# A change to a kernel

A Trainium2 kernel in Tile for eight cores. Each change is traced through the code before it is run; then its result is given, and at the end why.

## The inputs

From the reference program:

~~~python
kernel_name = 'mk_adaln_d1_jaxref_r8_700f6c'
~~~

The reference program's inputs, by name, type and shape, before any split over the cores:

~~~text
L0_attn_hidden_states: bfloat16 [4, 1024, 128]
L0_attn_Wqkv: bfloat16 [384, 128]
L0_attn_bqkv: bfloat16 [384]
L0_attn_Wd: bfloat16 [128, 128]
L0_attn_bd: bfloat16 [128]
L0_ffn_Wq: bfloat16 [512, 128]
L0_ffn_keys: bfloat16 [4, 128, 2, 64]
L0_ffn_down_embed: bfloat16 [2048, 128]
L0_ffn_up_embed: bfloat16 [2048, 128]
L0_ffn_Wg: bfloat16 [512, 128]
L0_ffn_Wu: bfloat16 [512, 128]
L0_ffn_Wd: bfloat16 [128, 512]
L0_c: bfloat16 [4, 128]
L0_wmod: bfloat16 [128, 768]
~~~

## The kernel

This version passes the check below. Parts that the changes do not touch are left out, as marked.

~~~python
import math
import numpy as np
import ml_dtypes
import concourse.bass as bass
import concourse.tile as tile
from concourse import mybir
from concourse.kernels.custom_comms.mesh import tile_mesh_allgather_device, tile_mesh_alltoall_device
BF = mybir.dt.bfloat16
F32 = mybir.dt.float32
U32 = mybir.dt.uint32
Alu = mybir.AluOpType
Act = mybir.ActivationFunctionType
AX = mybir.AxisListType
GRP = [list(range(8))]
# ... lines 15 to 17 left out
def _consts():
# ... lines 19 to 21 left out
    def put(name, arr):
        nonlocal pos
        a = np.zeros((128, arr.shape[1]), np.float32)
        a[: arr.shape[0]] = arr
        cols[name] = (pos, arr.shape[1])
        parts.append(a)
        pos += arr.shape[1]
    put("ident", np.eye(128))
    loc = np.arange(128) % 32
    put("maskL", (np.arange(32)[None] < loc[:, None]).astype(np.float32))
    put("bones", np.repeat(np.eye(4), 32, 0))
    put("eye32", (np.arange(32)[None] == loc[:, None]).astype(np.float32))
    put("iota", np.tile(np.arange(128, dtype=np.float32)[None], (128, 1)))
    put("oneB", np.stack([(np.arange(128) // 32 == b) for b in range(4)]).astype(np.float32))
    c14 = np.zeros((128, 4))
    c14[14::32, 2:4] = 1.0
    put("c14", c14)
    nq = np.zeros((128, 32))
    nk = np.zeros((128, 32))
    for hh in range(4):
        for f in (0, 1, 2, 3, 4, 5, 6, 7, 12, 13):
            nq[32 * hh + f, hh] = 1
        for f in (0, 1, 2, 3, 4, 5, 6, 7, 8, 9):
            nk[32 * hh + f, hh] = 1
    put("nq", nq)
    put("nk", nk)
    put("cmask", np.where(np.arange(128)[None] > np.arange(128)[:, None], -1e30, 0.0))
    t = np.arange(1024, dtype=np.float32)
    C, S = np.cos(t), np.sin(t)
    Tq = np.zeros((128, 1024))
    Tk = np.zeros((128, 1024))
    sc = 8.0 ** -0.5
    for hh in range(4):
        o = 32 * hh
        Tq[o : o + 2] = C
        Tq[o + 2 : o + 8] = 1
        Tq[o + 8 : o + 10] = C
# ... lines 59 to 62 left out
        Tk[o : o + 2] = C
# ... lines 64 to 66 left out
        Tk[o + 10 : o + 12] = C
# ... lines 68 to 72 left out
    cb = np.concatenate(parts, 1)
    qf = list(range(8)) + [0, 1, 1, 0, 1, 0]
    kf = list(range(8)) + [1, 0, 0, 1, 1, 0]
    arr = np.zeros((2, 128, 576), np.float32)
    for half in range(2):
        for g in range(2):
            for hh in range(4):
                head = half * 8 + hh * 2 + g
                for f in range(14):
                    arr[half, head * 8 + qf[f], g * 128 + hh * 32 + f] = 1
                    arr[half, head * 8 + kf[f], 256 + g * 128 + hh * 32 + f] = 1
# ... lines 84 to 87 left out
def kernel(tc, ins, outs):
# ... lines 89 to 98 left out
    def mm(o, l, r, start=True, stop=True, **k):
        return nc.tensor.matmul(o, l, r, start=start, stop=stop, skip_group_check=True, **k)
    sp_cm = tc.sbuf_pool(name="main", bufs=1)
# ... lines 102 to 112 left out
    rla = tc.sbuf_pool(name="rolla", bufs=2)
    ra = rla.__enter__()
    rl = tc.sbuf_pool(name="roll", bufs=2)
    rp = rl.__enter__()
    x_sb = rp.tile([128, 8, 128], BF, name="x_sb", tag="SW")
    xn = rp.tile([128, 8, 128], BF, name="xn", tag="SW")
    down_n = rp.tile([128, 16, 128], BF, name="down_n", tag="Q", bufs=1)
    stg = rp.tile([128, 32, 128], BF, name="stg", tag="Y", bufs=1)
    wq_n, keys_n, wg_n, wu_n, wdf_n = (stg[:, 4 * k : 4 * k + 4, :] for k in range(5))
    up_n = sp.tile([128, 16, 128], BF, name="up_n")
    def C(name, rows=128, a=0, n=None):
        p, w = CC[name]
        return cb[0:rows, p + a : p + a + (w if n is None else n)]
# ... lines 126 to 147 left out
    nc.sync.dma_start(out=wdf_n, in_=ins["L0_ffn_Wd"].rearrange("d (n k) -> d n k", k=128))
    ident = C("ident")
    iota = C("iota")
    hT = sp.tile([128, 1024], BF, name="hT")
    QF = [sp.tile([128, 1024], BF, name=f"QF{g}") for g in range(2)]
    KF = [sp.tile([128, 1024], BF, name=f"KF{g}") for g in range(2)]
    AV = [sp.tile([128, 64], BF, name=f"AV{i}") for i in range(8)]
    Ep = sp.tile([128, 4, 8, 2, 32], BF, name="Ep")
    dInit = sp.tile([128, 8, 72], BF, name="dInit")
    ones = sp.tile([128, 1], BF, name="ones")
    nc.vector.memset(ones[:], 1.0)
    ones1 = sp.tile([1, 128], BF, name="ones1")
    nc.vector.memset(ones1[:], 1.0)
    nhalf = sp.tile([128, 8], F32, name="nhalf")
    nc.gpsimd.memset(nhalf[:], -0.5)
    send = [sp.tile([64, 8, 32], BF, name=f"send{t}") for t in range(4)]
    recv = [sp.tile([64, 8, 32], BF, name=f"recv{t}") for t in range(4)]
    modv = sp.tile([128, 2], F32, name="modv")
    MOD = sp.tile([128, 512], F32, name="MOD")
    wdT = sp.tile([64, 2, 128], BF, name="wdT")
    BIAS = sp.tile([128, 128], F32, name="BIAS")
    fl3 = lambda t: t.rearrange("p a b -> p (a b)")
    def silu_small(dst, src, shape, tagn):
        th = sp.tile(shape, F32, name="th" + tagn)
        nc.scalar.activation(th[:], src, Act.Tanh, scale=0.5)
        nc.vector.tensor_scalar(th[:], th[:], 1.0, 0.5, Alu.add, Alu.mult)
# ... lines 174 to 180 stand in the diff
        return pp.tile(list(shape), dt, name=nm, tag="TF")
    def TU(nm="TU", shape=(128, 8, 32), dt=F32):
        return pp.tile(list(shape), dt, name=nm, tag="TU")
    def RAt(nm="RA", shape=(128, 128), dt=F32):
        return pp.tile(list(shape), dt, name=nm, tag="RA")
    def Wt(nm="w", shape=(128, 512), dt=F32):
        tag = "w"
        if not state["att"]:
            state["n"] += 1
            tag = ("w", "TF", "TU", "RA")[state["n"] % 4]
        return pp.tile(list(shape), dt, name=nm, tag=tag)
    scown = sp.tile([128, 1], BF, name="scown")
    st = sp.tile([128, 8, 6], F32, name="st")
    mv = sp.tile([128, 8, 2], F32, name="mv")
    rstd = sp.tile([128, 8], F32, name="rstd")
    WA = sp.tile([128, 576], BF, name="WA")
    BA = sp.tile([128, 4], F32, name="BA")
    prod = sp.tile([128, 2, 512], BF, name="prod")
# ... lines 199 to 204 stand in the diff
            nc.vector.bn_stats(st[:, n, :], x_sb[:, n, :])
        for n in ns:
            nc.vector.bn_aggr(mv[:, n, :], st[:, n, :])
        r = slice(c * 4, c * 4 + 4)
        nc.vector.tensor_scalar(rstd[:, r], mv[:, r, 1], 1e-5, None, Alu.add)
        gate["pool"] = nc.gpsimd.tensor_tensor(rstd[:, r], rstd[:, r], nhalf[:, r], Alu.pow)
    stats(0)
    silu_small(scown[:], cown[:], [128, 1], "a")
    mps = TU("mps", (128, 2))
    mm(mps[:, 0:1], wmod[:, 0:128], scown[:])
    mm(mps[:, 1:2], wmod[:, 128:256], scown[:], start=False)
    nc.vector.tensor_copy(modv[:, 0:1], mps[:, 0:1])
    nc.vector.tensor_scalar(modv[:, 1:2], mps[:, 1:2], 1.0, None, Alu.add)
    wps = Wt("wps")
    mm(wps[:, 0:256], wqkv[:, 0, :], arr[:, 0:256])
    mm(wps[:, 256:512], wqkv[:, 1, :], arr[:, 256:512], start=False)
    nc.scalar.copy(WA[:, 0:512], wps[:])
    wps2 = Wt("wps2")
    mm(wps2[:, 0:64], wqkv[:, 2, :], arr[:, 512:576])
    nc.scalar.copy(WA[:, 512:576], wps2[:, 0:64])
    bps = RAt("bps")
    for o in range(4):
        mm(bps[:, o : o + 1], arr[:, o * 128 : o * 128 + 128], bqkv[:, o // 2 : o // 2 + 1], start=(o == 0))
    nc.vector.tensor_tensor(BA[:], bps[:, 0:4], C("c14"), Alu.add)
    stats(1)
    def lnorm(c):
        tp = (TF, TU)[c]("tp", (128, 512), BF)
        for n in range(c * 4, c * 4 + 4):
            gate["dve"] = nc.vector.tensor_scalar(xn[:, n, :], x_sb[:, n, :], mv[:, n, 0:1], rstd[:, n : n + 1], Alu.subtract, Alu.mult)
            gate["pe"] = nc.tensor.transpose(tp[:, (n % 4) * 128 : (n % 4) * 128 + 128], xn[:, n, :], ident)
# ... lines 235 to 260 stand in the diff
            nc.vector.tensor_tensor(prod[:, g, :], QF[g][:, cs], KF[g][:, cs], Alu.mult)
            for i in range(4):
                k = i * 128
# ... lines 264 to 269 stand in the diff
            dE[:, r, :].unsqueeze(3).to_broadcast([128, 4, 8, 8]),
            Alu.mult,
        )
# ... lines 273 to 289 stand in the diff
        mm(row[0:1, :], nmb[:], ident)
        rs = sp.tile([1, 128], F32, name="nrs")
        nc.vector.tensor_copy(rs[:], row[0:1, :])
        pr = sp.tile([1, 64], F32, name="npr")
        nc.vector.tensor_tensor(pr[:], rs[:, 0:64], rs[:, 64:128], Alu.mult)
        pm1 = sp.tile([1, 1], F32, name="npm")
        nc.vector.reduce_max(pm1[:], pr[:], axis=AX.X)
        fl = sp.tile([1, 1], mybir.dt.int32, name="nfl")
        nc.vector.tensor_scalar(fl[:], pm1[:], 1000000.0, None, Alu.min)
        rv = nc.values_load(fl[0:1, 0:1], engines=[mybir.EngineType.PE, mybir.EngineType.DVE], min_val=0, max_val=1000000)
        with tc.If(rv > 5625):
            mt = [rp.tile([128, 128], BF, name=f"mt{g}", tag="SW") for g in range(2)]
            for g in range(2):
                nc.vector.memset(mt[g][:], 0.0)
            t2 = rp.tile([128, 128], F32, name="gt", tag="XB", bufs=1)
            m2 = sp.tile([128, 2], F32, name="m2")
            for i in range(8):
                qs = slice(i * 128, i * 128 + 128)
                for g in range(2):
                    for hh in range(4):
                        r = slice(32 * hh, 32 * hh + NF)
                        s_ = S4("sg")
                        sv = s_[:, 0:2, :].rearrange("p a b -> p (a b)")
                        n = (i + 1) * 128
                        for a in range(0, n, 512):
                            w = min(512, n - a)
                            mm(sv[:, a : a + w], QF[g][r, qs], KF[g][r, a : a + w])
                        nc.vector.tensor_tensor(t2[:], sv[:, n - 128 : n], C("cmask"), Alu.add)
                        nc.vector.reduce_max(m2[:, 0:1], t2[:], axis=AX.X)
                        if i:
                            nc.vector.reduce_max(m2[:, 1:2], sv[:, 0 : n - 128], axis=AX.X)
                            nc.vector.tensor_tensor(m2[:, 0:1], m2[:, 0:1], m2[:, 1:2], Alu.max)
                        nc.vector.tensor_scalar(mt[g][:, 32 * hh + 14 : 32 * hh + 15], m2[:, 0:1], -1.0, None, Alu.mult)
                    mp = RAt("mp")
                    mm(mp[:], mt[g][:], ident)
                    nc.vector.tensor_tensor(QF[g][:, qs], QF[g][:, qs], mp[:], Alu.add)
    def packed(c):
        ep = S4("ep")
        for i in range(4):
            for g in range(2):
                for hh in range(4):
                    r = slice(32 * hh, 32 * hh + NF)
                    for s in range(4):
# ... lines 333 to 338 stand in the diff
            )
            epv = Ep[:, hp * 2 : hp * 2 + 2, c * 4 : c * 4 + 4]
            nc.gpsimd.tensor_scalar(epv, epv, 1e38, None, Alu.min)
        yield 1
    ETs, TPs, done = {}, {}, set()
    def scores(i):
        ETs[i] = ET = ra.tile([128, i + 1, 8, 128], BF, name=f"ET{i}", tag=f"ET{i % 4}", bufs=1)
        qs = slice(i * 128, i * 128 + 128)
        for j0 in range(0, i + 1, 4):
            nj = min(4, i + 1 - j0)
            for g in range(2):
                s4 = S4("s_")
                for jj in range(nj):
                    for hh in range(4):
# ... lines 353 to 363 stand in the diff
            yield 1
        ET = ETs[i]
        PT = (TF, TU)[i % 2]
        EpL = ra.tile([128, 4, 2, 32], BF, name="EpL")
        nc.gpsimd.tensor_tensor(
            EpL[:], Ep[:, :, i, :, :], C("maskL").unsqueeze(1).to_broadcast([128, 8, 32]).rearrange("p (a b) d -> p a b d", a=4), Alu.mult
        )
        dZ = ra.tile([128, 8], F32, name="dZ")
        nc.vector.reduce_sum(dZ[:], EpL[:].rearrange("p a b d -> p (a b) d"), axis=AX.X)
        nc.gpsimd.tensor_tensor(dInit[:, i, 64:72], dZ[:], dE[:, i, :], Alu.add)
        Z = PT("Z", (128, 8))
        mm(Z[:], ident, dInit[:, i, 64:72])
        for j in range(i):
            for h in range(8):
                mm(Z[:, h : h + 1], ET[:, j, h, :], ones[:, 0:1], start=False)
# ... lines 379 to 419 stand in the diff
                mm(RA[:, h * 8 : h * 8 + 8], ET[:, j, h, :], AV[j][:, h * 8 : h * 8 + 8], start=False)
        for s in range(4):
            r = slice(32 * s, 32 * s + 32)
            if s:
                for h in range(8):
                    mm(RA[r, h * 8 : h * 8 + 8], ET[0 : 32 * s, i, h, 32 * s : 32 * s + 32], AV[i][0 : 32 * s, h * 8 : h * 8 + 8], start=False)
            R = ra.tile([128, 64], BF, name="R")
            nc.vector.tensor_tensor(
                R[r, :].rearrange("p (h c) -> p h c", c=8),
                RA[r, 0:64].rearrange("p (h c) -> p h c", c=8),
                Zi[r, :].unsqueeze(2).to_broadcast([32, 8, 8]),
                Alu.mult,
            )
            yield 1
            for h in range(8):
# ... lines 435 to 443 stand in the diff
        for _ in g:
            pass
    keysT = sp.tile([128, 4, 128], BF, name="keysT")
    downT = sp.tile([128, 16, 128], BF, name="downT")
    wgT = sp.tile([128, 4, 128], BF, name="wgT")
    wuT = sp.tile([128, 4, 128], BF, name="wuT")
    wdfT = sp.tile([128, 4, 128], BF, name="wdfT")
    wdfull = sp.tile([128, 128], BF, name="wdfull")
    Wc = sp.tile([128, 1024], BF, name="Wc")
    bvb = sp.tile([128, 128], BF, name="bvb")
# ... lines 454 to 459 stand in the diff
        scr = sp.tile([4, 128], F32, name="scr")
        nc.vector.tensor_copy(sc3[:, 0, :], sc4[:])
        nc.vector.tensor_tensor(scr[:], sc4[:], sc3[:, 0, :], Alu.subtract)
        nc.vector.tensor_copy(sc3[:, 1, :], scr[:])
        nc.vector.tensor_tensor(scr[:], scr[:], sc3[:, 1, :], Alu.subtract)
        nc.vector.tensor_copy(sc3[:, 2, :], scr[:])
        tq = Wt("tq", (128, 3, 4), BF)
        for n in range(3):
            nc.tensor.transpose(tq[:, n, :], sc3[:, n, :], ident[0:4, 0:4])
# ... lines 469 to 474 stand in the diff
            for n in range(3):
# ... lines 476 to 481 stand in the diff
        for src, dst in ((256, 0), (640, 384)):
            nc.scalar.activation(mabs[:], mods[:, src : src + 128], Act.Abs)
            nc.gpsimd.tensor_scalar(sgn[:], mods[:, src : src + 128], 0.0, 2.0, Alu.is_ge, Alu.mult)
            nc.gpsimd.tensor_scalar(sgn[:], sgn[:], -1.0, None, Alu.add)
            nc.gpsimd.tensor_scalar(mabs[:], mabs[:], 0.25, None, Alu.max)
            nc.gpsimd.tensor_tensor(mexp[:, dst : dst + 128], sgn[:], mabs[:], Alu.mult)
# ... lines 488 to 499 stand in the diff
                nc.tensor.transpose(t1[:, n * 128 : n * 128 + 128], sr, ident)
            nc.scalar.copy(dst, t1[:, 0 : len(srcs) * 128])
# ... lines 502 to 515 stand in the diff
        nc.tensor.transpose(t1[0:64, 256:384], wd_n[:, 64:128], ident)
# ... lines 517 to 522 stand in the diff
                r = slice(64 * p, 64 * p + 64)
# ... lines 524 to 529 stand in the diff
        mm(bp[:, 0:128], ones1[:], bd[:], start=False)
# ... lines 531 to 550 stand in the diff
        nc.vector.bn_stats(st2[:], xo[:])
# ... lines 552 to 680 stand in the diff
                G.rearrange("p (q a x) -> p q a x", a=4, x=16),
# ... lines 682 to 695 stand in the diff
        tile_mesh_allgather_device(tc, every[:], ob[:], "R p f -> S p R f", replica_groups=GRP)
        for b in range(4):
            nc.sync.dma_start(out=out[b, 256 * t : 256 * t + 256, :].rearrange("(r u) d -> u r d", u=32), in_=every[32 * b : 32 * b + 32, :, :])
        yield 1
    class Lane:
        def __init__(self, gens):
            self.q, self.w = list(gens), 0
        def step(self):
            if self.w > 1:
                self.w -= 1
                return
            while self.q:
                try:
                    self.w = next(self.q[0])
                    return
                except StopIteration:
                    self.q.pop(0)
        def finish(self):
            while self.q:
                self.w = 0
                self.step()
    def early():
        yield from packed(1)
        yield from scores(1)
        yield from scores(2)
# ... lines 721 to 738 stand in the diff
            tl[1].step()
            sl[0].step()
            sl[1].step()
        for i in range(8):
            if i + 3 < 8:
                sl[0].q.append(scores(i + 3))
                tl[(i + 3) % 2].q.append(tphase(i + 3))
            for _ in chain(i):
                tl[0].step()
                tl[1].step()
                sl[0].step()
                sl[1].step()
                for l in back:
                    l.step()
            while i + 1 < 8 and i + 1 not in TPs:
                tl[0].step()
                tl[1].step()
                sl[0].step()
                sl[1].step()
            if i in (1, 3, 5):
                if i == 1:
                    sl[1].finish()
                lane = Lane([ffn(i // 2)])
                lane.w = 4
                back.append(lane)
    state["att"] = False
    for l in back:
        l.finish()
    run(ffn(3))
    for cm in (pcm, rl, rla, sp_cm):
        cm.__exit__(None, None, None)
~~~

## The check

Each version is built for the chip and then run in the instruction-level simulator with its race detector on. The run must end, and the outputs must be finite and agree with the reference within bounds. A version can fail by a data race, a semaphore race, a deadlock, NaN or inf, wrong values, a read of memory that it has not written, or a refusal by the build. The simulator fills memory that was never written with NaN and refuses most reads of bytes that still belong to an earlier tile. Tile gives a tile its slot at its first write; tiles of one tag take their slots in the order in which the code first writes them, while other ready work may be reordered; a deadlock over slots is found when the kernel is built.

## Change 1, to the kernel above

~~~diff
--- before.py
+++ after.py
@@ -174,7 +174,7 @@
         nc.vector.tensor_tensor(dst, th[:], src, Alu.mult)
     pcm = tc.psum_pool(name="ps", bufs=1)
     pp = pcm.__enter__()
-    state = {"att": True, "n": 0}
+    state = {"att": True, "n": 0, "busy": False}
     def S4(nm="S"):
         return pp.tile([128, 4, 512], F32, name=nm, tag="S")
     def TF(nm="TF", shape=(128, 8, 64), dt=F32):
@@ -199,6 +199,7 @@
     dE = sp.tile([128, 8, 8], F32, name="dE")
     Vs = sp.tile([128, 64, 8], F32, name="Vs")
     gate = {}
+    sqs = []
     def stats(c):
         ns = range(c * 4, c * 4 + 4)
         for n in ns:
@@ -235,26 +236,40 @@
         gate["act"] = nc.scalar.activation(hT[:, c * 512 : c * 512 + 512], tp[:], Act.Identity, bias=modv[:, 0:1], scale=modv[:, 1:2])
     def feats(c):
         cs = slice(c * 512, c * 512 + 512)
-        fps = S4("fp")
+        fps = S4("fp") if c == 0 else None
+        alt = (TF, TU, RAt, Wt)
+        sq4 = rp.tile([128, 4, 512], BF, name="sq4", tag=("XB", "SW")[c], bufs=1 + c)
         for g in range(2):
             for a, (F, T) in enumerate(((QF, "Tq"), (KF, "Tk"))):
                 o = a * 2 + g
-                if o != 0:
-                    yield 1
-                fp = fps[:, o, :]
+                fp = fps[:, o, :] if c == 0 else alt[o]("fp", (128, 512))[:]
                 mm(fp, WA[:, o * 128 : o * 128 + 128], hT[:, cs])
                 if a == 0:
                     nc.vector.scalar_tensor_tensor(F[g][:, cs], fp, BA[:, o : o + 1], C(T)[:, cs], Alu.add, Alu.mult)
                 else:
-                    fa = rp.tile([128, 512], BF, name="fa")
+                    fa = rp.tile([128, 512], BF, name="fa", bufs=3)
                     nc.scalar.activation(fa[:], fp, Act.Identity, bias=BA[:, o : o + 1])
                     nc.vector.tensor_tensor(F[g][:, cs], fa[:], C(T)[:, cs], Alu.mult)
+                k = a * 2 + g
+                sq = sq4[:, k, :]
+                if a == 0:
+                    nc.scalar.activation(sq, F[g][:, cs], Act.Square)
+                else:
+                    nc.vector.tensor_tensor(sq, F[g][:, cs], F[g][:, cs], Alu.mult)
+                sqs.append((k, c, sq))
     def diagv(c):
+        while state["busy"]:
+            yield 1
+        state["busy"] = True
         vp = Wt("vp", (128, 4, 64))
         for n in range(4):
             mm(vp[:, n, :], hT[:, (c * 4 + n) * 128 : (c * 4 + n) * 128 + 128], WA[:, 512:576], start=(n == 0))
         nc.scalar.copy(fl3(Vs[:, c * 32 : c * 32 + 32, :]), fl3(vp[:]))
-        yield 1
+        state["busy"] = False
+        yield 1
+        while state["busy"]:
+            yield 1
+        state["busy"] = True
         dg = Wt("dg", (128, 32))
         for g in range(2):
             cs = slice(c * 512, c * 512 + 512)
@@ -264,6 +279,7 @@
                 mm(dg[:, i * 8 + g : i * 8 + 8 : 2], prod[:, g, k : k + 128], C("bones"), start=(g == 0 and i == 0))
         r = slice(c * 4, c * 4 + 4)
         nc.scalar.activation(fl3(dE[:, r, :]), dg[:], Act.Exp)
+        state["busy"] = False
         nc.vector.tensor_tensor(
             dInit[:, r, 0:64].rearrange("p i (h c) -> p i h c", c=8),
             Vs[:, c * 32 : c * 32 + 32, :].rearrange("p (i h) c -> p i h c", i=4),
@@ -273,17 +289,11 @@
         yield 1
     def guard():
         nm = sp.tile([128, 2], F32, name="nm")
-        nps = [TF("np0", (128, 512)), TU("np1", (128, 512))]
-        for k, src in enumerate((QF[0], QF[1], KF[0], KF[1])):
-            sq = rp.tile([128, 1024], BF, name="sq", tag="SW")
-            if k % 2:
-                nc.scalar.activation(sq[:], src[:], Act.Square)
-            else:
-                nc.vector.tensor_tensor(sq[:], src[:], src[:], Alu.mult)
-            for c in range(2):
-                mm(nps[c][32 * k : 32 * k + 32, :], C("nq" if k < 2 else "nk"), sq[:, c * 512 : c * 512 + 512])
+        np_ = S4("np")
+        for k, c, sq in sqs:
+            mm(np_[32 * k : 32 * k + 32, c, :], C("nq" if k < 2 else "nk"), sq)
         for c in range(2):
-            nc.vector.tensor_reduce(nm[:, c : c + 1], nps[c][:], axis=AX.X, op=Alu.max)
+            nc.vector.tensor_reduce(nm[:, c : c + 1], np_[:, c, :], axis=AX.X, op=Alu.max)
         nmb = sp.tile([128, 1], BF, name="nmb")
         nc.vector.tensor_tensor(nmb[:], nm[:, 0:1], nm[:, 1:2], Alu.max)
         row = RAt("nrow")
@@ -333,6 +343,7 @@
                         sl = slice((c * 4 + i) * 128 + 32 * s, (c * 4 + i) * 128 + 32 * s + 32)
                         o = (i * 2 + g) * 32
                         mm(ep[32 * s : 32 * s + 32, hh, o : o + 32], QF[g][r, sl], KF[g][r, sl], start=(i == 0 and g == 0))
+        yield 1
         for hp in range(2):
             nc.scalar.activation(
                 Ep[:, hp * 2 : hp * 2 + 2, c * 4 : c * 4 + 4].rearrange("p h b c d -> p h (b c d)"), ep[:, hp * 2 : hp * 2 + 2, 0:256], Act.Exp
@@ -353,11 +364,14 @@
                         r = slice(32 * hh, 32 * hh + NF)
                         js = slice((j0 + jj) * 128, (j0 + jj) * 128 + 128)
                         mm(s4[:, hh, jj * 128 : jj * 128 + 128], KF[g][r, js], QF[g][r, qs], start=(jj == 0))
+                yield 1
                 for hh in range(4):
                     nc.scalar.activation(
                         ET[:, j0 : j0 + nj, hh * 2 + g, :], s4[:, hh, 0 : nj * 128].rearrange("p (j q) -> p j q", q=128), Act.Exp
                     )
-                yield 1 if nj < 3 else 3
+                    if hh == 1 and nj > 2:
+                        yield 1
+                yield 1
         done.add(i)
     def tphase(i):
         while i not in done:
@@ -379,41 +393,57 @@
         for s in range(1, 4):
             for h in range(8):
                 mm(Z[32 * s : 32 * s + 32, h : h + 1], ET[0 : 32 * s, i, h, 32 * s : 32 * s + 32], ones[0 : 32 * s, 0:1], start=False)
-        yield 2
+        yield 1
         Zi = ra.tile([128, 8], F32, name="Zi", bufs=4)
         nc.vector.reciprocal(Zi[:], Z[:])
         F = ra.tile([128, 8, 32], BF, name="F0")
         FT = ra.tile([128, 8, 32], BF, name="FT0")
         nc.gpsimd.tensor_tensor(F[:], EpL[:].rearrange("p a b d -> p (a b) d"), Zi[:].unsqueeze(2).to_broadcast([128, 8, 32]), Alu.mult)
+        yield 1
         nc.vector.transpose(fl3(FT[:]), fl3(F[:]))
         FTT = ra.tile([128, 8, 64], BF, name="FTT1")
         nc.gpsimd.tensor_tensor(FTT[:, :, 32:64], FT[:], C("eye32").unsqueeze(1).to_broadcast([128, 8, 32]), Alu.add)
+        yield 2
         NT, cur = FT, F
         for k in range(1, 6):
-            lo, hi = (0 if k < 5 else 32), (32 if k == 1 else 64)
             pa = PT("pa", (128, 8, 64))
             for h in range(8):
                 for s in range(4):
                     r = slice(32 * s, 32 * s + 32)
-                    rhs = NT[r, h, :] if k == 1 else FTT[r, h, lo:hi]
-                    mm(pa[r, h, lo:hi], cur[r, h, :], rhs, start=(h == 0))
+                    if k == 1:
+                        mm(pa[r, h, 0:32], cur[r, h, :], NT[r, h, :], start=(h == 0))
+                        mm(pa[r, h, 32:64], NT[r, h, :], cur[r, h, :], start=False)
+                    elif k < 4:
+                        mm(pa[r, h, :], cur[r, h, :], FTT[r, h, :], start=(h == 0))
+                    else:
+                        mm(pa[r, h, 32:64], cur[r, h, :], FTT[r, h, 32:64], start=(h == 0))
+                        if k == 4:
+                            mm(pa[r, h, 0:32], FTT[r, h, 0:32], cur[r, h, :], start=False)
+            yield 1
             if k == 5:
                 TT = ra.tile([128, 8, 32], BF, name="T5", bufs=4)
                 nc.vector.tensor_tensor(TT[:], pa[:, :, 32:64], FTT[:, :, 32:64], Alu.add)
                 break
             new = ra.tile([128, 8, 64], BF, name=f"FTT{k + 1}") if k > 1 else FTT
             nxt = ra.tile([128, 8, 32], BF, name=f"F{k}")
-            nc.scalar.copy(new[:, :, 0:32], pa[:, :, 0:32])
-            nc.vector.transpose(nxt[:], new[:, :, 0:32])
-            if k > 1:
+            if k == 4:
+                nc.scalar.copy(nxt[:], pa[:, :, 0:32])
+            else:
+                nc.scalar.copy(new[:, :, 0:32], pa[:, :, 0:32])
+            if k == 1:
+                nc.scalar.copy(nxt[:], pa[:, :, 32:64])
+            else:
                 nc.vector.tensor_tensor(new[:, :, 32:64], pa[:, :, 32:64], FTT[:, :, 32:64], Alu.add)
+            yield 1
+            if k in (2, 3):
+                nc.vector.transpose(nxt[:], new[:, :, 0:32])
+                yield 1
             FTT, cur = new, nxt
-            yield 2
         TPs[i] = TT, Zi
         yield 1
     def chain(i):
         ET, (TT, Zi) = ETs[i], TPs[i]
-        RA = RAt("RA", (128, 128))
+        RA = RAt("RA", (128, 256))
         mm(RA[:, 0:64], ident, dInit[:, i, 0:64])
         for j in range(i):
             for h in range(8):
@@ -435,9 +465,8 @@
                 mm(RA[r, 64 + h * 8 : 72 + h * 8], TT[r, h, :], R[r, h * 8 : h * 8 + 8], start=(h == 0))
             nc.vector.tensor_copy(AV[i][r, :], RA[r, 64:128])
             yield 1
-        at = Wt("at")
-        mm(at[0:64, 0:128], AV[i][:], ident)
-        nc.vector.tensor_copy(fl3(send[i // 2][:, (i % 2) * 4 : (i % 2) * 4 + 4, :]), at[0:64, 0:128])
+        mm(RA[0:64, 128:256], AV[i][:], ident)
+        nc.vector.tensor_copy(fl3(send[i // 2][:, (i % 2) * 4 : (i % 2) * 4 + 4, :]), RA[0:64, 128:256])
         if i % 2 == 1:
             tile_mesh_alltoall_device(tc, recv[i // 2][:], send[i // 2][:], replica_groups=GRP)
     def run(g):
@@ -454,6 +483,8 @@
     xb = sp.tile([128, 4, 128], F32, name="xb")
     gaT, sbT, cbT, gbT = (MOD[:, k * 128 : k * 128 + 128] for k in range(4))
     def prep():
+        while state["busy"]:
+            yield 1
         sc4 = sp.tile([4, 128], F32, name="sc4")
         silu_small(sc4[:], call[:], [4, 128], "b")
         sc3 = sp.tile([4, 3, 128], BF, name="sc3")
@@ -469,6 +500,8 @@
         scT = sp.tile([128, 3, 4], BF, name="scT")
         nc.vector.tensor_copy(scT[:], tq[:])
         yield 1
+        while state["busy"]:
+            yield 1
         mods = sp.tile([4, 768], F32, name="mods")
         for c, (lo, hi) in enumerate(((0, 512), (512, 768))):
             m4 = Wt("m4")
@@ -476,6 +509,8 @@
                 mm(m4[0:4, 0 : hi - lo], scT[:, n, :], wmod[:, lo:hi], start=(n == 0), stop=(n == 2))
             nc.scalar.copy(mods[:, lo:hi], m4[0:4, 0 : hi - lo])
             yield 1
+            while state["busy"]:
+                yield 1
         mexp = sp.tile([4, 512], F32, name="mexp")
         mabs = sp.tile([4, 128], F32, name="mabs")
         sgn = sp.tile([4, 128], F32, name="sgn")
@@ -488,12 +523,16 @@
         nc.gpsimd.tensor_copy(mexp[:, 128:256], mods[:, 384:512])
         nc.gpsimd.tensor_scalar(mexp[:, 256:384], mods[:, 512:640], 1.0, None, Alu.add)
         yield 3
+        while state["busy"]:
+            yield 1
         oneB = sp.tile([4, 128], F32, name="oneB")
         nc.gpsimd.tensor_copy(oneB[:], C("oneB", 4))
         me = Wt("me")
         mm(me[:], oneB[:], mexp[:])
         nc.scalar.copy(MOD[:], me[:])
         yield 1
+        while state["busy"]:
+            yield 1
         def tgrp(dst, srcs):
             t1 = Wt("t1", (128, 1024), BF)
             for n, sr in enumerate(srcs):
@@ -502,14 +541,24 @@
         for a in range(4):
             tgrp(fl3(downT[:, a * 4 : a * 4 + 4, :]), [down_n[:, a * 4 + n, :] for n in range(4)])
             yield 1
+            while state["busy"]:
+                yield 1
         tgrp(fl3(keysT[:]), [keys_n[:, n, :] for n in range(4)])
         yield 1
+        while state["busy"]:
+            yield 1
         tgrp(fl3(wgT[:]), [wg_n[:, n, :] for n in range(4)])
         yield 1
+        while state["busy"]:
+            yield 1
         tgrp(fl3(wuT[:]), [wu_n[:, n, :] for n in range(4)])
         yield 1
+        while state["busy"]:
+            yield 1
         tgrp(fl3(wdfT[:]), [wdf_n[:, n, :] for n in range(4)])
         yield 1
+        while state["busy"]:
+            yield 1
         t1 = Wt("t1", (128, 1024), BF)
         nc.tensor.transpose(t1[:, 0:128], wd_n[:], ident)
         nc.tensor.transpose(t1[0:64, 128:256], wd_n[:, 0:64], ident)
@@ -517,6 +566,8 @@
         nc.scalar.copy(wdfull[:], t1[:, 0:128])
         nc.scalar.copy(fl3(wdT[:]), t1[0:64, 128:384])
         yield 1
+        while state["busy"]:
+            yield 1
         for p in range(2):
             wcp = Wt("wcp")
             for h in range(4):
@@ -524,6 +575,8 @@
                 mm(wcp[:, h * 128 : h * 128 + 128], wq_n[r, h, :], keysT[r, h, :], start=(h == 0))
             nc.scalar.copy(Wc[:, p * 512 : p * 512 + 512], wcp[:])
             yield 1
+            while state["busy"]:
+                yield 1
         nc.gpsimd.tensor_copy(bvb[:], bqkv[:, 2:3].to_broadcast([128, 128]))
         bp = Wt("bp")
         mm(bp[:, 0:128], bvb[:], wdfull[:], stop=False)
@@ -531,20 +584,28 @@
         nc.vector.tensor_tensor(BIAS[:], bp[:, 0:128], gaT, Alu.mult)
         nc.gpsimd.tensor_tensor(xb[:], xres[:], BIAS[:].unsqueeze(1).to_broadcast([128, 4, 128]), Alu.add)
         yield 1
+        while state["busy"]:
+            yield 1
     with tc.issue_after(gate["pool"].ins):
         iotaY = sp.tile([128, 128, 32], BF, name="iotaY")
         nc.gpsimd.tensor_copy(iotaY[:], iota.unsqueeze(2).to_broadcast([128, 128, 32]))
     def ffn(t):
         W = Wt
-        tanh = t < 2
+        tanh = t < 3
         xo = rp.tile([128, 128], F32, name="xo")
         rc = rp.tile([64, 2, 128], BF, name="rc")
         nc.gpsimd.tensor_copy(rc[:].rearrange("p h (b u) -> p h b u", u=32), recv[t][:].rearrange("p (b h) u -> p h b u", h=2))
+        while state["busy"] and state["att"]:
+            yield 1
+        state["busy"] = True
         ap_ = W("ap_")
         for hf in range(2):
             mm(ap_[:, 0:128], rc[:, hf, :], wdT[:, hf, :], start=(hf == 0), stop=(hf == 1))
+        yield 1
         nc.vector.tensor_tensor(xo[:], ap_[:, 0:128], gaT, Alu.mult)
+        state["busy"] = False
         nc.vector.tensor_tensor(xo[:], xo[:], xb[:, t, :], Alu.add)
+        yield 1
         st2 = rp.tile([128, 6], F32, name="st2")
         mv2 = rp.tile([128, 2], F32, name="mv2")
         rs2 = rp.tile([128, 1], F32, name="rs2")
@@ -552,129 +613,209 @@
         nc.vector.bn_aggr(mv2[:], st2[:])
         nc.vector.tensor_scalar(rs2[:], mv2[:, 1:2], 1e-5, None, Alu.add)
         nc.gpsimd.tensor_tensor(rs2[:], rs2[:], nhalf[:, 0:1], Alu.pow)
+        yield 3
         hn = rp.tile([128, 128], F32, name="hn")
         nc.vector.tensor_scalar(hn[:], xo[:], mv2[:, 0:1], rs2[:], Alu.subtract, Alu.mult)
         nc.vector.tensor_tensor(hn[:], hn[:], cbT, Alu.mult)
+        yield 1
         hb = rp.tile([128, 128], BF, name="hb")
         nc.vector.tensor_tensor(hb[:], hn[:], sbT, Alu.add)
-        yield 4
+        yield 1
+        while state["busy"] and state["att"]:
+            yield 1
+        state["busy"] = True
         tps = W("tps", (128, 128), BF)
         nc.tensor.transpose(tps[:], hb[:], ident)
+        yield 1
         h2 = rp.tile([128, 128], BF, name="h2")
         nc.vector.tensor_copy(h2[:], tps[:])
+        state["busy"] = False
         yield 1
         vx = rp.tile([128, 8, 8], F32, name="vx")
         vi = rp.tile([128, 8, 8], U32, name="vi")
+        vf = rp.tile([128, 8, 8], F32, name="vf")
+        cand = rp.tile([128, 4, 8, 8], F32, name="cand", bufs=1)
+        top = rp.tile([128, 4, 8], F32, name="top")
+        pk = rp.tile([128, 4, 8], U32, name="pk")
+        SW = rp.tile([128, 128, 16], BF, name="SW")
+        sgt = rp.tile([128, 512], BF, name="sgt")
+        am = rp.tile([128, 4, 128], BF, name="am")
         for p in range(2):
+            while state["busy"] and state["att"]:
+                yield 1
+            state["busy"] = True
             sim = W("sim")
             mm(sim[:], h2[:], Wc[:, p * 512 : p * 512 + 512])
+            yield 1
+            sims = rp.tile([128, 512], F32, name="sims", bufs=1)
+            nc.scalar.copy(sims[:], sim[:])
+            state["busy"] = False
+            yield 1
             for q in range(4):
-                nc.vector.max(vx[:, p * 4 + q, :], sim[:, q * 128 : q * 128 + 128])
+                nc.vector.max(vx[:, p * 4 + q, :], sims[:, q * 128 : q * 128 + 128])
+                if q == 1:
+                    yield 1
+            yield 1
             for q in range(4):
-                nc.vector.max_index(vi[:, p * 4 + q, :], vx[:, p * 4 + q, :], sim[:, q * 128 : q * 128 + 128])
+                nc.vector.max_index(vi[:, p * 4 + q, :], vx[:, p * 4 + q, :], sims[:, q * 128 : q * 128 + 128])
+                if q == 1:
+                    yield 1
+            yield 1
+        def gate_up():
+            for a in range(4):
+                while state["busy"] and state["att"]:
+                    yield 1
+                state["busy"] = True
+                w_ = W("w_")
+                for n in range(4):
+                    mm(w_[:, n * 128 : n * 128 + 128], downT[:, a * 4 + n, :], h2[:], start=(n == 0))
+                yield 1
+                swv = SW[:, :, a * 4 : a * 4 + 4].rearrange("p t x -> p x t")
+                wv = w_[:].rearrange("p (b t) -> p b t", t=128)
+                if tanh:
+                    th = rp.tile([128, 4, 128], F32, name="th", bufs=1)
+                    th1 = rp.tile([128, 4, 128], BF, name="th1")
+                    wc_ = rp.tile([128, 4, 128], BF, name="wc_")
+                    nc.scalar.activation(fl3(th[:]), w_[:], Act.Tanh, scale=0.5)
+                    nc.scalar.copy(fl3(wc_[:]), w_[:])
+                    state["busy"] = False
+                    nc.gpsimd.tensor_scalar(th1[:], th[:], 1.0, None, Alu.add)
+                    nc.gpsimd.tensor_tensor(swv, th1[:], wc_[:], Alu.mult)
+                else:
+                    nc.scalar.activation(swv, wv, Act.Silu)
+                    state["busy"] = False
+                yield 1
+            while state["busy"] and state["att"]:
+                yield 1
+            state["busy"] = True
+            mg = W("mg")
+            for n in range(4):
+                mm(mg[:, n * 128 : n * 128 + 128], wgT[:, n, :], h2[:], start=(n == 0))
+            yield 1
+            if tanh:
+                th = rp.tile([128, 4, 128], F32, name="th", bufs=1)
+                th1 = rp.tile([128, 4, 128], BF, name="th1")
+                wc_ = rp.tile([128, 4, 128], BF, name="wc_")
+                nc.scalar.activation(fl3(th[:]), mg[:], Act.Tanh, scale=0.5)
+                nc.scalar.copy(fl3(wc_[:]), mg[:])
+                state["busy"] = False
+                nc.gpsimd.tensor_scalar(fl3(th1[:]), fl3(th[:]), 1.0, None, Alu.add)
+                nc.gpsimd.tensor_tensor(sgt[:], fl3(th1[:]), fl3(wc_[:]), Alu.mult)
+            else:
+                nc.scalar.activation(sgt[:], mg[:], Act.Silu)
+                state["busy"] = False
+            yield 1
+            while state["busy"] and state["att"]:
+                yield 1
+            state["busy"] = True
+            mu = W("mu")
+            for n in range(4):
+                mm(mu[:, n * 128 : n * 128 + 128], wuT[:, n, :], h2[:], start=(n == 0))
+            yield 1
+            nc.vector.scalar_tensor_tensor(fl3(am[:]), sgt[:], 0.5 if tanh else 1.0, mu[:], Alu.mult, Alu.mult)
+            state["busy"] = False
+            yield 1
+        def topk():
+            nc.gpsimd.tensor_copy(vf[:], vi[:])
+            nc.vector.tensor_tensor(
+                cand[:], vx[:, 0:4, :].unsqueeze(3).to_broadcast([128, 4, 8, 8]), vx[:, 4:8, :].unsqueeze(2).to_broadcast([128, 4, 8, 8]), Alu.add
+            )
+            yield 1
+            for h in range(4):
+                nc.vector.max(top[:, h, :], cand[:, h].rearrange("p a b -> p (a b)"))
+            yield 1
+            for h in range(4):
+                nc.vector.max_index(pk[:, h, :], top[:, h, :], cand[:, h].rearrange("p a b -> p (a b)"))
+            yield 1
+            ij = rp.tile([128, 2, 32], U32, name="ij")
+            pkf = pk[:].rearrange("p a b -> p (a b)")
+            nc.vector.tensor_scalar(ij[:, 0], pkf, 3, None, Alu.logical_shift_right)
+            nc.vector.tensor_scalar(ij[:, 1], pkf, 7, None, Alu.bitwise_and)
+            ijf = rp.tile([128, 2, 32], BF, name="ijf")
+            nc.gpsimd.tensor_copy(ijf[:], ij[:])
+            pe = rp.tile([128, 4, 8], F32, name="pe")
+            nc.vector.tensor_tensor(pe[:], top[:], top[:, :, 0:1].to_broadcast([128, 4, 8]), Alu.subtract)
+            nc.scalar.activation(pe[:], pe[:], Act.Exp)
+            yield 1
+            oh = rp.tile([128, 64, 8], F32, name="oh", bufs=1)
+            nc.vector.tensor_tensor(
+                oh[:], fl3(ijf[:]).unsqueeze(2).to_broadcast([128, 64, 8]), iota[:, 0:8].unsqueeze(1).to_broadcast([128, 64, 8]), Alu.is_equal
+            )
+            nc.gpsimd.tensor_tensor(
+                oh[:].rearrange("p (a k) i -> p a k i", a=8),
+                oh[:].rearrange("p (a k) i -> p a k i", a=8),
+                vf[:].unsqueeze(2).to_broadcast([128, 8, 8, 8]),
+                Alu.mult,
+            )
+            yield 1
+            ps = rp.tile([128, 4], F32, name="psm")
+            nc.vector.reduce_sum(ps[:], pe[:], axis=AX.X)
+            nc.vector.reciprocal(ps[:], ps[:])
+            if tanh:
+                nc.vector.tensor_scalar(ps[:], ps[:], 0.5, None, Alu.mult)
+            VV = rp.tile([128, 3, 4, 8], BF, name="VV")
+            nc.vector.tensor_tensor(VV[:, 2], pe[:], ps[:].unsqueeze(2).to_broadcast([128, 4, 8]), Alu.mult)
             yield 2
-        vf = rp.tile([128, 8, 8], F32, name="vf")
-        nc.gpsimd.tensor_copy(vf[:], vi[:])
-        cand = rp.tile([128, 4, 8, 8], F32, name="cand")
-        nc.vector.tensor_tensor(
-            cand[:], vx[:, 0:4, :].unsqueeze(3).to_broadcast([128, 4, 8, 8]), vx[:, 4:8, :].unsqueeze(2).to_broadcast([128, 4, 8, 8]), Alu.add
-        )
-        top = rp.tile([128, 4, 8], F32, name="top")
-        pk = rp.tile([128, 4, 8], U32, name="pk")
-        for h in range(4):
-            nc.vector.max(top[:, h, :], cand[:, h].rearrange("p a b -> p (a b)"))
-        for h in range(4):
-            nc.vector.max_index(pk[:, h, :], top[:, h, :], cand[:, h].rearrange("p a b -> p (a b)"))
-        ij = rp.tile([128, 2, 32], U32, name="ij")
-        pkf = pk[:].rearrange("p a b -> p (a b)")
-        nc.vector.tensor_scalar(ij[:, 0], pkf, 3, None, Alu.logical_shift_right)
-        nc.vector.tensor_scalar(ij[:, 1], pkf, 7, None, Alu.bitwise_and)
-        ijf = rp.tile([128, 2, 32], F32, name="ijf")
-        nc.gpsimd.tensor_copy(ijf[:], ij[:])
-        oh = rp.tile([128, 64, 8], F32, name="oh")
-        nc.vector.tensor_tensor(
-            oh[:], fl3(ijf[:]).unsqueeze(2).to_broadcast([128, 64, 8]), iota[:, 0:8].unsqueeze(1).to_broadcast([128, 64, 8]), Alu.is_equal
-        )
-        nc.gpsimd.tensor_tensor(
-            oh[:].rearrange("p (a k) i -> p a k i", a=8),
-            oh[:].rearrange("p (a k) i -> p a k i", a=8),
-            vf[:].unsqueeze(2).to_broadcast([128, 8, 8, 8]),
-            Alu.mult,
-        )
-        pe = rp.tile([128, 4, 8], F32, name="pe")
-        nc.vector.tensor_tensor(pe[:], top[:], top[:, :, 0:1].to_broadcast([128, 4, 8]), Alu.subtract)
-        nc.scalar.activation(pe[:], pe[:], Act.Exp)
-        ps = rp.tile([128, 4], F32, name="psm")
-        nc.vector.reduce_sum(ps[:], pe[:], axis=AX.X)
-        nc.vector.reciprocal(ps[:], ps[:])
-        if tanh:
-            nc.vector.tensor_scalar(ps[:], ps[:], 0.5, None, Alu.mult)
-        VV = rp.tile([128, 3, 4, 8], BF, name="VV")
-        nc.vector.tensor_tensor(VV[:, 2], pe[:], ps[:].unsqueeze(2).to_broadcast([128, 4, 8]), Alu.mult)
-        ixy = rp.tile([128, 2, 32], F32, name="ixy")
-        nc.vector.reduce_sum(fl3(ixy[:]), oh[:], axis=AX.X)
-        big = rp.tile([128, 32], F32, name="big")
-        nc.vector.tensor_scalar(big[:], ixy[:, 0], 16.0, 127.0, Alu.is_ge, Alu.mult)
-        vfl = VV[:].rearrange("p a b c -> p a (b c)")
-        nc.vector.tensor_tensor(vfl[:, 1], big[:], ixy[:, 1], Alu.max)
-        nc.vector.tensor_scalar(vfl[:, 0], ixy[:, 0], 15.0, None, Alu.min)
-        SW = rp.tile([128, 128, 16], BF, name="SW")
-        for a in range(4):
-            w_ = W("w_")
-            for n in range(4):
-                mm(w_[:, n * 128 : n * 128 + 128], downT[:, a * 4 + n, :], h2[:], start=(n == 0))
-            swv = SW[:, :, a * 4 : a * 4 + 4].rearrange("p t x -> p x t")
-            wv = w_[:].rearrange("p (b t) -> p b t", t=128)
-            if tanh:
-                th = rp.tile([128, 4, 128], BF, name="th")
-                nc.scalar.activation(fl3(th[:]), w_[:], Act.Tanh, scale=0.5)
-                nc.vector.scalar_tensor_tensor(swv, th[:], 1.0, wv, Alu.add, Alu.mult)
-            else:
-                nc.scalar.activation(swv, wv, Act.Silu)
-            yield 1
-        mg = W("mg")
-        for n in range(4):
-            mm(mg[:, n * 128 : n * 128 + 128], wgT[:, n, :], h2[:], start=(n == 0))
-        sgt = rp.tile([128, 512], F32, name="sgt", bufs=1)
-        if tanh:
-            nc.scalar.activation(sgt[:], mg[:], Act.Tanh, scale=0.5)
-            nc.vector.scalar_tensor_tensor(sgt[:], sgt[:], 1.0, mg[:], Alu.add, Alu.mult)
-        else:
-            nc.scalar.activation(sgt[:], mg[:], Act.Silu)
-        yield 1
-        mu = W("mu")
-        for n in range(4):
-            mm(mu[:, n * 128 : n * 128 + 128], wuT[:, n, :], h2[:], start=(n == 0))
-        am = rp.tile([128, 4, 128], BF, name="am")
-        nc.vector.scalar_tensor_tensor(fl3(am[:]), sgt[:], 0.5 if tanh else 1.0, mu[:], Alu.mult, Alu.mult)
-        yield 1
+            ixy = rp.tile([128, 2, 32], F32, name="ixy")
+            nc.vector.reduce_sum(fl3(ixy[:]), oh[:], axis=AX.X)
+            yield 1
+            big = rp.tile([128, 32], F32, name="big")
+            nc.vector.tensor_scalar(big[:], ixy[:, 0], 16.0, 127.0, Alu.is_ge, Alu.mult)
+            vfl = VV[:].rearrange("p a b c -> p a (b c)")
+            nc.vector.tensor_tensor(vfl[:, 1], big[:], ixy[:, 1], Alu.max)
+            nc.vector.tensor_scalar(vfl[:, 0], ixy[:, 0], 15.0, None, Alu.min)
+            yield 1
+            res.append(vfl)
+        res = []
+        gu, tk = gate_up(), topk()
+        live = [tk, gu]
+        while live:
+            for g in list(live):
+                try:
+                    next(g)
+                except StopIteration:
+                    live.remove(g)
+            yield 1
+        vfl = res[0]
+        while state["busy"] and state["att"]:
+            yield 1
+        state["busy"] = True
         vt = W("vt")
         for t4 in range(4):
             for v in range(3):
                 mm(vt[32 * t4 : 32 * t4 + 32, v * 32 : v * 32 + 32], vfl[:, v], ident[:, 32 * t4 : 32 * t4 + 32], start=(v == 0))
+        yield 1
         vts = rp.tile([128, 3, 32], BF, name="vts")
         nc.vector.tensor_copy(fl3(vts[:]), vt[:, 0:96])
+        state["busy"] = False
+        pm = rp.tile([128, 4, 32], BF, name="pm")
+        nc.vector.tensor_tensor(pm[:], vts[:, 2].unsqueeze(1).to_broadcast([128, 4, 32]), C("bones").unsqueeze(2).to_broadcast([128, 4, 32]), Alu.mult)
+        yield 1
         X = rp.tile([128, 16, 32], BF, name="X", bufs=1)
         nc.vector.tensor_tensor(X[:], iotaY[:, 0:16, :], vts[:, 0].unsqueeze(1).to_broadcast([128, 16, 32]), Alu.is_equal)
-        pm = rp.tile([128, 4, 32], BF, name="pm")
-        nc.vector.tensor_tensor(pm[:], vts[:, 2].unsqueeze(1).to_broadcast([128, 4, 32]), C("bones").unsqueeze(2).to_broadcast([128, 4, 32]), Alu.mult)
+        yield 1
         XB = rp.tile([128, 4, 16, 32], BF, name="XB", bufs=1)
-        nc.vector.tensor_tensor(XB[:], X[:].unsqueeze(1).to_broadcast([128, 4, 16, 32]), pm[:].unsqueeze(2).to_broadcast([128, 4, 16, 32]), Alu.mult)
+        for a in range(2):
+            al = slice(2 * a, 2 * a + 2)
+            nc.vector.tensor_tensor(
+                XB[:, al], X[:].unsqueeze(1).to_broadcast([128, 2, 16, 32]), pm[:, al].unsqueeze(2).to_broadcast([128, 2, 16, 32]), Alu.mult
+            )
+            yield 1
         Y = rp.tile([128, 128, 32], BF, name="Y", bufs=1)
         for c in range(4):
             cs = slice(c * 32, c * 32 + 32)
             nc.vector.tensor_tensor(Y[:, cs, :], iotaY[:, cs, :], vts[:, 1].unsqueeze(1).to_broadcast([128, 32, 32]), Alu.is_equal)
-        yield 4
+            yield 1
         Q = rp.tile([128, 16, 128], BF, name="Q", bufs=1)
         for u in range(4):
-            if state["att"]:
-                G = W("G")[:]
-            else:
-                if u == 0:
-                    g4 = S4("G4")
-                G = g4[:, u, :]
+            while state["busy"] and state["att"]:
+                yield 1
+            state["busy"] = True
+            G = W("G")[:]
             for q in range(8):
                 mm(G[:, q * 64 : q * 64 + 64], Y[:, :, u * 8 + q], XB[:, :, :, u * 8 + q].rearrange("p a b -> p (a b)"), start=(q == 0))
+            if state["att"]:
+                yield 1
             ql = slice(u * 8, u * 8 + 8)
             nc.vector.tensor_tensor(
                 Q[:].rearrange("p x (a q) -> p q a x", a=4)[:, ql],
@@ -682,14 +823,20 @@
                 SW[:].rearrange("p (a q) x -> p q a x", a=4)[:, ql],
                 Alu.mult,
             )
-            yield 1
+            state["busy"] = False
+            yield 1
+        while state["busy"] and state["att"]:
+            yield 1
+        state["busy"] = True
         o_ = W("o_")
         for n in range(4):
             mm(o_[:, 0:128], am[:, n, :], wdfT[:, n, :], start=(n == 0), stop=False)
         for n in range(16):
             mm(o_[:, 0:128], Q[:, n, :], up_n[:, n, :], start=False, stop=(n == 15))
+        yield 1
         fo = rp.tile([128, 128], F32, name="fo")
         nc.vector.tensor_tensor(fo[:], o_[:, 0:128], gbT, Alu.mult)
+        state["busy"] = False
         ob = rp.tile([128, 128], BF, name="ob")
         nc.vector.tensor_tensor(ob[:], fo[:], xo[:], Alu.add)
         every = rp.tile([128, 8, 128], BF, name="every")
@@ -721,18 +868,16 @@
         yield from diagv(1)
     lnorm(0)
     lnorm(1)
-    run(feats(0))
-    run(feats(1))
-    pl = Lane([prep()])
-    for _ in range(60):
-        pl.step()
+    feats(0)
+    feats(1)
     guard()
-    with tc.manual_schedule(engines={mybir.EngineType.PE}):
+    ENG = mybir.EngineType
+    with tc.manual_schedule(engines={ENG.PE, ENG.DVE, ENG.Activation}):
         run(packed(0))
         run(scores(0))
         run(diagv(0))
         tl = [Lane([tphase(0), tphase(2)]), Lane([tphase(1)])]
-        sl = [Lane([early()]), pl]
+        sl = [Lane([early()]), Lane([prep()])]
         back = []
         while 0 not in TPs:
             tl[0].step()
~~~

### Trace

1. The diff, in order:
   - `state` gains `busy`, and a list `sqs` is added.
   - `feats` becomes a plain function. For c=1 it uses PSUM tags TF, TU, RA and w, and `sq4` takes SBUF tag XB (c=0) or SW (c=1).
   - `diagv`, `prep` and `ffn` take or test `busy` around tag w.
   - `guard` puts `np_` in tag S.
   - `packed` and `scores` yield before their exps.
   - `tphase` gets new products for k=1 and k=4 and more yields.
   - `chain` folds `at` into RA columns 128:256.
   - `ffn` is cut into far more yields, with `gate_up` and `topk` interleaved, and `G` moves from S to W.
   - The 60 early `prep` steps go away.
   - `manual_schedule` now covers PE, DVE and Activation.

2. `feats` and `guard`. `sq4` is 4·512·2 = 4096 B, the same as XB [4,16,32] BF. With c=1 in SW (two slots), the holders are `x_sb` and `xn`, and `x_sb` is finished with after `lnorm(1)`. In `np_`, each pair (k, c) writes quadrant k of bank c, so every start=True clears only its own region. k = a*2+g gives QF for k<2, which matches "nq". All eight pieces are appended before `guard()` runs. Values hold.

3. `tphase` arithmetic, where matmul gives l.T @ r.
   - k=1: columns 0:32 are (F²)ᵀ and columns 32:64 are NTᵀ·cur = F², copied into `nxt`.
   - k=2 and k=3: the low half is squared and then transposed by DVE into F⁴ and F⁸.
   - k=4: the low half is FTT_loᵀ·cur = F⁸·F⁸ = F¹⁶, copied into `nxt`. `new[:, :, 0:32]` stays unwritten.
   - k=5 reads only `FTT[r, h, 32:64]`, so the unwritten half is never read.
   - Flags: for each quadrant the first matmul has start at h=0 and the second has start=False on other columns. The Trainium skill states that first_mm clears bank × quadrant bits, and later matmuls with clear bits overwrite. This is consistent.

4. `chain`: `mm(RA[0:64, 128:256], AV[i][:], ident)` carries start=True and clears quadrants 0 and 1 of the bank, but only after the s=3 copy to `AV`, when no accumulation is still open. 256 fp32 fit one bank.

5. Does tag S get a second user between the matmuls and the delayed exps? `packed(1)`, `scores(i)` and `diagv(1)` all sit in lane `sl[0]`, which is sequential. `G` no longer uses S. TF and TU belong to `tl[0]` and `tl[1]`, one tphase each. Tag w is held across yields only by `ffn`, with `busy` set. `sl[1].finish()` runs at i=1 before any ffn lane exists, so prep cannot spin for ever there. PSUM slots are in order.

6. With DVE, PE and Activation fixed to code order, SBUF slots need the same test. `ra` first: Zi and T5 have 4 buffers, and tphases i to i+3 are the most outstanding; `tphase(i+3)` is appended only after `chain(i-1)` ended. ET tag i%4 is reused under the same condition. Both hold.

7. Now the `rp` tiles in `ffn`. `rl = tc.sbuf_pool(name="roll", bufs=2)`, and `xo = rp.tile([128, 128], F32, name="xo")` has no own bufs, so there are two slots. `xo` is first written by `nc.vector.tensor_tensor(xo[:], ap_[:, 0:128], gaT, Alu.mult)` and last read by `nc.vector.tensor_tensor(ob[:], fo[:], xo[:], Alu.add)`, at the very end. Can three ffn be alive at once?

8. Back steps. `chain(i)` yields twice for each s, 8 in all, and `back` is stepped only in that loop; the `while i + 1 < 8 and i + 1 not in TPs` loop steps only tl and sl. `ffn(0)` is appended after chain(1), `ffn(1)` after chain(3), `ffn(2)` after chain(5). Count from `ffn(0)`: chains 2 to 5 give steps 1–32, chains 6 and 7 give 33–48. `lane.w = 4` makes the first three steps idle, so `ffn(0)` starts at step 4, `ffn(1)` at 20, `ffn(2)` at 36.

9. Length of `ffn(0)`, as offsets from its start with no busy delay:
   - ap_ 0, xo 1, stats 2, hn 5 (yield 3), hb 6, tps 7, h2 8.
   - p=0 from 9 to 14, p=1 from 15 to 20.
   - gate_up with topk: 12 yielding rounds, 21 to 32, then round 33, where the exhausted generator is removed and the loop still yields.
   - vt 34, vts and pm 35, X 36, XB 37–38, Y 39–42.
   - G: two steps for each u, 43 to 50. o_ at 51, fo and ob at 52.

   So the last read of `xo` by `ffn(0)`, counted with `att` still set, comes at step 4+52 = 56; with `att` off each u of `G` takes one step, which makes it step 53 at the earliest. That is past step 48, where the manual block ends and `for l in back: l.finish()` emits the rest. Busy waits only push it later.

10. `ffn(1)` writes its `xo` at about step 21 and takes the second slot. `ffn(2)` emits ap_ at step 36 and its `xo` write at step 37. Could `busy` hold `ffn(2)` back beyond step 48? Lanes are stepped in the order 0, 1, 2. Each holder releases at its next step and then yields, so a step in which `ffn(1)` releases while `ffn(0)` is spinning leaves `busy` clear when `ffn(2)` is stepped. The margin is about twelve steps, so the write falls inside the block.

11. Consequence: the DVE write of the third `xo` needs a slot. Slot one frees only after `ob` of `ffn(0)`, slot two after `ob` of `ffn(1)`. Both are DVE instructions later in code order, after the manual block. Inside the block DVE cannot reorder past the blocked write, and both `ob` need results of DVE instructions of `ffn(0)` and `ffn(1)` that stand behind it there, so they never run. In the old `ffn`, the yields summed to about 4+1+2·2+6+4+4 = 23, so `ffn(0)` finished before `ffn(2)` began, and DVE was not in the manual set.

12. Other tiles, briefly. `sims` (bufs=1) lives over offsets 10–20 with a lag of 16 between lanes, so it clears. `cand` and `oh` are short-lived. `th` is read by GpSimd, which is free to run. The full SBUF total cannot be formed from what is printed.

13. Ranking: the arithmetic, PSUM tags and `ra` slots hold. The `xo` slot cycle arises on every schedule that respects DVE order: three tiles live with two slots, the releasing reads behind the waiting write. The forecast is a deadlock over slots, found while the kernel is built.

Verdict before the run: it deadlocks (chance of passing: 7 in 100).

### Result

The version deadlocked.

~~~text
concourse.bass_interp.DeadlockException: Deadlock detected!
Tile xo_4925 (needed by I-4942, InstTensorTensor from kernel.py::605) is waiting for a slot of tag 'xo' (without tag= or offset=, a tile's tag is its name) of pool 'roll' (bufs=2); all of that tag's slots are held by xo_2918, xo_3810.
Tile mu_4986 (needed by I-4987, InstMatmult from kernel.py::100) is waiting for a slot of tag 'w' of pool 'ps' (bufs=1); all of that tag's slots are held by ap__4928.
If the tiles on a line above must be live at the same time, raise bufs= for their tag or give some of them another tag.
Core 0, ins I-4943, InstTensorTensor from kernel.py::607 deadlocked waiting for instruction I-4942, InstTensorTensor from kernel.py::605 to complete in instruction I-4943
Core 0, ins I-4952, InstTensorCopy from kernel.py::466 deadlocked waiting for instruction I-4943, InstTensorTensor from kernel.py::607 to start in instruction I-4952
Core 0, ins I-4988, InstMatmult from kernel.py::100 deadlocked waiting for instruction I-4987, InstMatmult from kernel.py::100 to start in instruction I-4988
Core 0, ins I-4989, InstMatmult from kernel.py::100 deadlocked waiting for instruction I-4987, InstMatmult from kernel.py::100 to start in instruction I-4989
Core 0, ins I-4994, InstBNStats from kernel.py::612 deadlocked waiting for instruction I-4943, InstTensorTensor from kernel.py::607 to complete in instruction I-4994
Core 0, ins I-4994, InstBNStats from kernel.py::612 deadlocked waiting for instruction I-4952, Inst
~~~

## Trying a fix

Steps 7 to 11 found this: xo_4925 is the third xo, held out by xo_2918 and xo_3810. The wait of mu_4986 behind ap__4928 follows from it. A third xo slot is needed; hn, read out within a few DVE instructions, can give up one of equal size.

~~~diff
--- before.py
+++ after.py
@@ -593,5 +593,5 @@
         W = Wt
         tanh = t < 3
-        xo = rp.tile([128, 128], F32, name="xo")
+        xo = rp.tile([128, 128], F32, name="xo", bufs=3)
         rc = rp.tile([64, 2, 128], BF, name="rc")
         nc.gpsimd.tensor_copy(rc[:].rearrange("p h (b u) -> p h b u", u=32), recv[t][:].rearrange("p (b h) u -> p h b u", h=2))
@@ -615,5 +615,5 @@
         nc.gpsimd.tensor_tensor(rs2[:], rs2[:], nhalf[:, 0:1], Alu.pow)
         yield 3
-        hn = rp.tile([128, 128], F32, name="hn")
+        hn = rp.tile([128, 128], F32, name="hn", bufs=1)
         nc.vector.tensor_scalar(hn[:], xo[:], mv2[:, 0:1], rs2[:], Alu.subtract, Alu.mult)
         nc.vector.tensor_tensor(hn[:], hn[:], cbT, Alu.mult)
~~~

Three lanes now have three xo slots, and the pool total stays that of the failing version. hn spans about two steps while lanes start 16 apart, so one slot suffices. By step 48 ffn(2) reaches only h2, vx and sims, whose older holders are read out earlier. A hidden slot cycle or a space overflow that the deadlock masked remains possible, but less likely. Chance of passing: 77 in 100.

The patched version passed the check.

The run confirms that the third `xo` slot ends the deadlock and that the SBUF total fits; the patched version was not run on a chip. The patch cures the fault for the check, with all lanes and yields kept. It gives up the second `hn` slot. A later start of `ffn(2)`, through `lane.w`, may be another place to mend, at the cost of overlap; no run tried it.

## Why change 1 failed

The deciding rule is that a tile gets its slot at its first write, and an engine in `tc.manual_schedule` keeps the code order of the region's instructions, so a write that waits for a slot also blocks what that engine has behind it in the region, and with it every read that would free a slot but depends on that work. The first part comes from the statement of the check. That the engine keeps code order is read from the messages, in which I-4952, a DVE copy, waits for I-4943, another DVE instruction, to start. The cycle is also closed without the DVE order: `ap_` of `ffn(2)` holds the only slot of tag `w` until the `xo` write reads it, and `ffn(0)` needs that slot for `mu` before its `ob` can free an `xo` slot. Before the change the short `ffn` finished before the lane two later began, and DVE was not in the manual set.

On a chip. The build stops while the instructions are being ordered, so no program exists and nothing reaches a chip.

The trace in hindsight. Steps 7 to 11 decided it. Step 1 is loose on `G`: the old code already took it from `W` while `state["att"]` was set, and from `S` only afterwards.

The failing run settles step 10's doubt: `ffn(2)` did reach its `xo` write inside the block. `mu_4986` comes after `ap__4928`, so it is likely that of `ffn(0)`, delayed by `busy` past its undelayed step 35.

The pass of the patched version settles what step 12 left open: no other tag blocks the build. The space suffices too, since one `xo` slot more and one `hn` slot of the same size less leave the total of the failing version. A fourth `xo`, in `run(ffn(3))`, is written after the lanes finish and needs no fourth slot.

To carry over. When a change splits an interleaved generator into more yields, or fixes another engine to code order, count the steps from each tile's first write to its last read against the starts of the later lanes, and compare the number live with `bufs`.
